# A change to a kernel

A Trainium2 kernel in Tile. Each change is traced through the code before it is run; then its result is given, and at the end why.

## The inputs

From the reference program:

~~~python
kernel_name = 'mk_flamingo_gated_d2_seqx_r4_202b23'
~~~

The reference program's inputs, by name, type and shape:

~~~text
x: float32 [16, 256, 256]
ctx_1024: float32 [16, 77, 256]
fside_BxSxS2_0: float32 [16, 256, 77]
mask_BxSxS2_ik1: int32 [16, 256, 77]
g_xattn: float32 [2]
g_ffn: float32 [2]
L0_xattn_ln1_g: float32 [256]
L0_xattn_ln1_b: float32 [256]
L0_xattn_ln2_g: float32 [256]
L0_xattn_ln2_b: float32 [256]
L0_xattn_Wq: float32 [256, 1024]
L0_xattn_Wkv: float32 [256, 2048]
L0_xattn_Wo: float32 [1024, 256]
L0_ffn_router_w: float32 [8, 256]
L0_ffn_expert_weights: float32 [8, 256, 256]
L1_xattn_wq_k: float32 [256, 256]
L1_xattn_wq_b: float32 [256]
L1_xattn_wk_k: float32 [256, 256]
L1_xattn_wk_b: float32 [256]
L1_xattn_wv_k: float32 [256, 256]
L1_xattn_wv_b: float32 [256]
L1_xattn_wo_k: float32 [256, 256]
L1_xattn_wo_b: float32 [256]
L1_ffn_Wq: float32 [256, 512]
L1_ffn_Wk: float32 [256, 512]
L1_ffn_Wv: float32 [256, 512]
L1_ffn_Wqa: float32 [256, 64]
L1_ffn_Wqb: float32 [64, 512]
L1_ffn_Wka: float32 [256, 64]
L1_ffn_Wkb: float32 [64, 512]
L1_ffn_Wg1a: float32 [256, 16]
L1_ffn_Wg1b: float32 [16, 512]
L1_ffn_bg1: float32 [512]
L1_ffn_Wg2a: float32 [256, 16]
L1_ffn_Wg2b: float32 [16, 512]
L1_ffn_bg2: float32 [512]
L1_ffn_We: float32 [256, 4]
L1_ffn_Wga: float32 [256, 64]
L1_ffn_Wgb: float32 [64, 512]
L1_ffn_norm_w: float32 [64]
L1_ffn_Wo: float32 [512, 256]
~~~

## The kernel

This version passes the check below. Parts that the changes do not touch are left out, as marked.

~~~python
from contextlib import ExitStack
import numpy as np
import concourse.bass as bass
import concourse.tile as tile
from concourse import mybir
from concourse._compat import with_exitstack
from concourse.masks import make_identity
F32 = mybir.dt.float32
I32 = mybir.dt.int32
AF = mybir.ActivationFunctionType
ALU = mybir.AluOpType
AX = mybir.AxisListType
PSUM = bass.MemoryType.PSUM
P = 128
B, S, D = 16, 256, 256
# ... lines 16 to 26 left out
    def __init__(self, tc, engine, tied=True):
        self.tc, self.engine, self.tied = tc, engine, tied
# ... lines 29 to 33 left out
def flamingo_kernel(tc: tile.TileContext, t, out):
    nc = tc.nc
    with tc.tile_pool(name="flag", bufs=1) as fp:
        check = {n: fp.tile(shape, F32, tag=n, name=n) for n, shape in (
            ("esum", [P, 2 * S]), ("rsum", [P, S]), ("most", [P, 2 * B]), ("uneven", [P, B]),
            ("gates", [P, 2 * B]), ("second", [P, 16]), ("logs", [P, 2 * B]),
# ... lines 40 to 48 left out
def layers(ctx: ExitStack, tc: tile.TileContext, t, out, check):
# ... lines 50 to 63 left out
    def load_w(name, rows, cols, pool=cp):
        w = pool.tile([P, rows // P, cols], F32, tag=name, name=name)
        src = t[name].rearrange("(k p) f -> p k f", p=P)
        step = min(rows // P, max(1, (1 << 20) // (P * cols * 4)))
        for k in range(0, rows // P, step):
            nc.sync.dma_start(out=w[:, k:k + step, :], in_=src[:, k:k + step, :])
# ... lines 70 to 112 left out
        before, offs = (ws1.tile(shape, F32, tag=n, name=n) for n, shape in (
            ("before", [P, 5, 32]), ("offs", [P, 2, 2, 8])))
# ... lines 115 to 123 left out
    ident = const("ident", [P, P])
    make_identity(nc, ident)
# ... lines 126 to 139 left out
    def layernorm(dst, src, p, n):
# ... lines 141 to 143 left out
        for i in range(n):
            dve3.bn_stats(bst[:p, i, :], src[:, i, :])
            dve3.bn_aggr(mv[:p, i, :], bst[:p, i, :])
        rsqrt_eps(rstd[:p, :n], mv[:p, :n, 1], 1.0, n, p)
        for i in range(n):
            dve3.tensor_scalar(dst[:, i, :], src[:, i, :], mv[:p, i, 0:1], rstd[:p, i:i + 1],
                                    ALU.subtract, ALU.mult)
    def moments(src, p=P, n=2, by_act=False):
# ... lines 152 to 154 left out
        for i in range(n):
            dve.bn_stats(bst[:p, i, :], src[:, i, :])
# ... lines 157 to 168 left out
    def normed(dst, src, mv, rs, p=P, n=2):
        for i in range(n):
            act.activation(dst[:, i, :], src[:, i, :], AF.Identity, bias=rs[:p, 1, i:i + 1],
# ... lines 172 to 177 left out
    def softmax_last(pool, tag, src, shape):
        a = shape[1]
        mx = st.tile([P, a], F32, tag=tag + "mx", name=tag + "mx")
        dve3.tensor_reduce(mx, src, AX.X, ALU.max)
        e = pool.tile(shape, F32, tag=tag, name=tag)
        dve3.tensor_tensor(e, src, bc(mx, shape, 2), ALU.subtract)
# ... lines 184 to 200 left out
    NK, KC = S + S2, 111
    def stage0():
        with ExitStack() as sx:
# ... lines 204 to 208 left out
            def bank(name):
                return pss.tile([P, 512], F32, tag="ps", name=name)
# ... lines 211 to 218 left out
            def keys_values(b):
                kvT[b] = w2.tile([P, 2, NK], F32, tag="kvT", name="kvT")
                for k in range(2):
                    ps = bank("tr")
                    for i in range(2):
                        nc.tensor.transpose(ps[:, i * P:(i + 1) * P], xn[b][:, i, k * P:(k + 1) * P], ident)
                    nc.tensor.transpose(ps[:, S:NK], cn[b][:, 0, k * P:(k + 1) * P], ident[:S2, :S2])
# ... lines 226 to 269 left out
            def values(b, m, i, p, den):
# ... lines 271 to 273 left out
                for j in range(2):
                    ps = bank("pT")
                    for c in range(3):
                        nc.tensor.transpose(ps[:KC, c * P:(c + 1) * P], p[:, j, c * KC:(c + 1) * KC], ident)
                    src = ps[:KC, :3 * P].rearrange("p (c q) -> p c q", c=3)
                    if j == 0:
                        nc.scalar.copy(pT[:, j], src)
                    else:
                        nc.vector.tensor_copy(pT[:, j], src)
# ... lines 283 to 291 left out
            def project(b):
                for i in range(2):
                    oT = w2.tile([P, 8, P], F32, tag="oT", name="oT")
                    for h in range(2):
                        ps = bank("oT")
                        for m in range(4):
                            nc.tensor.transpose(ps[:, m * P:(m + 1) * P],
                                                o[b][:, i, (4 * h + m) * P:(4 * h + m + 1) * P], ident)
# ... lines 300 to 325 left out
    class Route:
# ... lines 327 to 335 left out
        def norm(self, b):
            self.xn[b] = ws1.tile([P, 2, D], F32, tag=f"rxn{b % 2}", name="rxn")
            normed(self.xn[b], xs[b], *self.mv.pop(b))
        def turn(self, b, bank, portion=None):
# ... lines 340 to 347 left out
            for k in range(2):
                for i in range(2):
                    pe.transpose(ps[:, (2 * k + i) * P:(2 * k + i + 1) * P], xn[:, i, k * P:(k + 1) * P], ident)
            act.copy(xnT, ps.rearrange("p (k s) -> p k s", k=2))
        def logits(self, b, bank):
            ps, xnT = bank("rt"), self.xnT.pop(b)
# ... lines 354 to 362 left out
        def exps(self, b):
            z = self.ps.pop(b)[:, :, :8]
# ... lines 365 to 385 left out
        def weigh(self, b):
            (h1, h2), (m2, den) = self.hs[b], self.m2.pop(b)
# ... lines 388 to 404 left out
        def weighted(self, b):
            if b < 0:
                return []
            w, add, xn = self.e.pop(b), self.add.pop(b), self.xn.pop(b)
# ... lines 409 to 423 left out
        def place(self, b):
            (_, h1, h2), ps, count = self.hs.pop(b), self.ps.pop(b), check["rows"][:, b // 8]
            base = st.tile([P, 2, 2, 8], F32, tag="base", name="base")
            at = st.tile([P, 2, 2, 2, 8], F32, tag="at", name="at")
            row = st.tile([P, 2, 2, 2], F32, tag="row", name="row")
# ... lines 429 to 443 left out
        def next_gather(self):
            if not self.gathers:
                return
            b, i, k = self.gathers.pop(0)
# ... lines 448 to 463 left out
    def stage0_fast():
        with ExitStack() as sx:
# ... lines 466 to 469 left out
                return pairs.tile([P, 2, 512], F32, tag="ps", name=name)
            def bank(name):
                return pair(name)[:, 0, :]
# ... lines 473 to 486 left out
            def normed_y(b):
                y[b] = w1.tile([P, 2, D], F32, tag="y", name="y")
                normed(y[b], xs[b], *mvs.pop((b, "x")))
            def normed_all(b):
                xn[b] = w1.tile([P, 2, D], F32, tag="xn", name="xn")
                normed(xn[b], y.pop(b), *mvs.pop((b, "y")))
                if b in c_new:
                    n = c_count(c_new[b])
                    cn[b] = w1.tile([P, 1, D], F32, tag="cn", name="cn")
                    normed(cn[b][:n], cs[b][:n].unsqueeze(1), *mvs.pop((b, "c")), n, 1)
            def turn(b):
# ... lines 498 to 501 left out
                for k in range(2):
                    ps = both[:, k, :]
                    for i in range(2):
                        pe.transpose(ps[:, i * P:(i + 1) * P], xn[b][:, i, k * P:(k + 1) * P], ident)
                    if n:
                        pe.transpose(ps[:, S:S + n], cn[b][:n, 0, k * P:(k + 1) * P], ident[:n, :n])
# ... lines 508 to 528 left out
            def all_values(b, turns=lambda *a: None, between=()):
# ... lines 530 to 546 left out
                for c in range(2):
# ... lines 548 to 552 left out
                    if between:
                        between.pop(0)()
# ... lines 555 to 569 left out
            def scores(b, g):
                x_qk = qk.pop((b, g))
# ... lines 572 to 639 left out
            def warm(src, n):
                ps = bank("warm")
                for _ in range(n):
                    pe.matmul(ps[:, :D], ones, src, start=True, stop=True)
# ... lines 644 to 714 left out
            return pss.tile([P, 512], F32, tag="ps", name=name)
# ... lines 716 to 722 left out
    def w3_load(name, shape, src=None):
        x = c3(name, shape)
        src = t[src or name]
        weights.append((x, src if len(src.shape) == len(shape) else src.rearrange("(k p) f -> p k f", p=P)))
# ... lines 727 to 735 left out
    def load_weights(n):
        for x, src in weights[:n]:
            nc.sync.dma_start(out=x, in_=src)
# ... lines 739 to 741 left out
    def normed_T(pool, bank, xn):
        xnT = pool.tile([P, 2, S], F32, tag="xnT", name="xnT")
        ps = bank("tr")
        for k in range(2):
            for i in range(2):
                nc.tensor.transpose(ps[:, (2 * k + i) * P:(2 * k + i + 1) * P], xn[:, i, k * P:(k + 1) * P], ident)
        nc.scalar.copy(xnT, ps.rearrange("p (k s) -> p k s", k=2))
        return xnT
    def stage1():
        with ExitStack() as sx:
# ... lines 752 to 754 left out
            def bank(name):
                return pss.tile([P, 512], F32, tag="ps", name=name)
            def route(b):
# ... lines 758 to 760 left out
                ps = bank("rt")
# ... lines 762 to 805 left out
    def stage2():
        with ExitStack() as sx:
# ... lines 808 to 811 left out
            def bank(name):
                return pss.tile([P, 512], F32, tag="ps", name=name)
            def prepare(b):
# ... lines 815 to 825 left out
                for k in range(2):
                    nc.tensor.transpose(ps[:, k * S2:(k + 1) * S2], cs[b][:, k * P:(k + 1) * P], ident[:S2, :S2])
# ... lines 828 to 873 left out
            def values(b, i, pg, den, v):
                pT = w2.tile([S2, 16, P], F32, tag="pT", name="pT")
                for g in range(4):
                    ps = bank("pT")
                    for j in range(4):
                        nc.tensor.transpose(ps[:S2, j * P:(j + 1) * P], pg[:, 4 * g + j, :], ident)
                    src = ps[:S2, :].rearrange("p (j q) -> p j q", j=4)
                    if g == 3:
                        nc.vector.tensor_copy(pT[:, 4 * g:4 * g + 4, :], src)
                    else:
                        nc.scalar.copy(pT[:, 4 * g:4 * g + 4, :], src)
# ... lines 885 to 893 left out
                for k in range(2):
                    nc.tensor.transpose(ps[:, k * P:(k + 1) * P], o[:, k * P:(k + 1) * P], ident)
# ... lines 896 to 915 left out
    def stage1_fast(keep, prep, bank):
        with ExitStack() as sx:
# ... lines 918 to 923 left out
                return psx.tile([P, 512], F32, tag="ps", name=name)
# ... lines 925 to 935 left out
            def mask(b):
                mk = mks.pop(b)
# ... lines 938 to 974 left out
            def turned(u):
                x, _, e, lo, hi = place_of(u)
                ps = own_bank("xT")
                for i in range(lo, hi):
                    for k in range(2):
                        pe.transpose(ps[:, (2 * (i - lo) + k) * P:(2 * (i - lo) + k + 1) * P],
                                     xin[x][:, i, k * P:(k + 1) * P], ident)
# ... lines 982 to 984 left out
            def expert(u):
                x, half, e, lo, hi = place_of(u)
                ps, xt = own_bank("ex"), xT.pop(u)
# ... lines 988 to 997 left out
            last = B - 1
            half = 8 * per
            def weighted():
                for x in route.weighted(last):
                    x()
            weighted = []
            def weigh_rows(n):
                if n == 0:
                    weighted.extend(route.weighted(last))
                weighted[n]()
            steps = {0: [(route.ranks, last - 1, bank)], 1: [(route.place, last - 1), (route.stats, last)],
                     3: [(route.norm, last)], 5: [(route.turn, last, bank)], 6: [(route.logits, last, bank)],
                     7: [(route.exps, last)], 8: [(route.choose, last)], 9: [(route.weigh, last)],
                     10: [(route.ranks, last, bank), (weigh_rows, 0)], 11: [(weigh_rows, 1), (route.place, last)],
# ... lines 1012 to 1015 left out
            for n in range(4):
                steps.setdefault(2 + n, []).append((route.scatter, last - 1, n))
                steps.setdefault(13 + n, []).append((route.scatter, last, n))
# ... lines 1019 to 1044 left out
    class Prepare:
# ... lines 1046 to 1054 left out
        def norm(self, b):
            self.xn[b] = self.pool.tile([P, 2, D], F32, tag="xn", name="xn")
            normed(self.xn[b], xs[b], *self.mv.pop(b))
# ... lines 1058 to 1062 left out
        def turn(self, b):
            x, ps = self.xn.pop(b), self.bank("tr")
            xnT = self.xnT[b] = self.pool.tile([P, 2, S], F32, tag="xnT", name="xnT")
            for k in range(2):
                for i in range(2):
                    pe.transpose(ps[:, (2 * k + i) * P:(2 * k + i + 1) * P], x[:, i, k * P:(k + 1) * P], ident)
            act.copy(xnT, ps.rearrange("p (k s) -> p k s", k=2))
        def queries(self, b):
            xnT, ps = self.xnT.pop(b), self.bank("q")
# ... lines 1072 to 1078 left out
    def stage2_fast(prep, bank, begin):
        with ExitStack() as sx:
# ... lines 1081 to 1091 left out
            def scores(b, c):
# ... lines 1093 to 1101 left out
                if c == 0:
                    gpx[b] = bank("gpx")
                    act.copy(gpx[b][:S2, :S], gps.pop(b))
# ... lines 1105 to 1109 left out
            def values(b, c):
# ... lines 1111 to 1114 left out
                for lo, x in ((0, pgs.pop((b, c))), (S, es.pop((b, c)))):
# ... lines 1116 to 1124 left out
            def outputs(b, c):
                ps, rd = ods.pop((b, c))
# ... lines 1127 to 1130 left out
            def project(b):
                ps, x = bank("proj"), oT.pop(b)
# ... lines 1133 to 1176 left out
    def stage3():
        with ExitStack() as sx:
# ... lines 1179 to 1181 left out
            def bank(name):
                return pss.tile([P, 512], F32, tag="ps", name=name)
            def tokens(i):
                return slice(i * P, (i + 1) * P)
            def prepare(b):
# ... lines 1187 to 1189 left out
                low = w2.tile([P, 2, S], F32, tag="low", name="low")
                for c in range(2):
                    ps = bank("low")
# ... lines 1193 to 1195 left out
                    if c == 0:
                        nc.vector.tensor_copy(low[:, c, :], ps[:, :S])
                    else:
                        nc.vector.tensor_scalar(low[:, c, :], ps[:, :S], vec[:, V_ONE:V_ONE + 1], None, ALU.add)
                ps = bank("rt")
                for i in range(2):
                    for k in range(2):
                        nc.tensor.matmul(ps[:, 4 * i:4 * i + 4], xnT[:, k, tokens(i)], we3[:, k, :],
# ... lines 1204 to 1210 left out
                for i in range(2):
                    nc.tensor.transpose(ps[:4, i * P:(i + 1) * P], hot[:, i, :], ident)
                    nc.tensor.transpose(ps[:4, (2 + i) * P:(3 + i) * P], rw[:, i, :], ident)
# ... lines 1214 to 1216 left out
                for i in range(2):
                    nc.tensor.matmul(same[:, tokens(i)], hT[:, 0, tokens(i)], hT[:, 0, tokens(i)],
# ... lines 1219 to 1232 left out
                for i in range(2):
                    ps = bank("v")
                    for k in range(2):
                        nc.tensor.matmul(ps, xnT[:, k, tokens(i)], wv3[:, k, :], start=k == 0, stop=k == 1)
                    nc.scalar.copy(v[:, i, :], ps)
                    ps = bank("k2")
                    nc.tensor.matmul(ps, low[64:P, 0, tokens(i)], lbk[64:P, :], start=True, stop=True)
# ... lines 1240 to 1251 left out
                    for n, (lo, hi) in enumerate(((64, 81), (96, 113), (0, 64))):
                        ps = bank("z")
                        nc.tensor.matmul(ps, low[lo:hi, 1, tokens(i)], lbg[lo:hi, :], start=True, stop=True)
# ... lines 1255 to 1264 left out
                return b, xnT, low, em, am, v, k2, gk, gw, o
            def factors(m, n, xnT, low, em, k2, gk):
# ... lines 1267 to 1273 left out
                else:
                    for i in range(2):
                        nc.tensor.transpose(kq[:, tokens(i)], k2[:, i, cols], ident)
                    nc.tensor.matmul(kq[:, S:], lbk[:64, cols], low[:64, 0, :], start=True, stop=True)
# ... lines 1278 to 1321 left out
            def finish(b, gw, o):
# ... lines 1323 to 1332 left out
                for i in range(2):
                    ps = bank("oT")
                    for m in range(4):
                        nc.tensor.transpose(ps[:, m * P:(m + 1) * P], o[:, i, m * P:(m + 1) * P], ident)
# ... lines 1337 to 1346 left out
            for u in range(B):
                b, xnT, low, em, am, v, k2, gk, gw, o = ahead
                ready, done = None, []
                for m in range(4):
                    for n in range(2):
                        f = factors(m, n, xnT, low, em, k2, gk)
                        if ready is not None:
                            done.append(products(*ready, am))
                        ready = f
                        if len(done) == 2:
                            values(m - 1, *done, v, o)
                            done = []
                    if m == 0 and ended is not None:
                        finish(*ended)
                    if m == 1 and b + 1 < B:
                        ahead = prepare(b + 1)
                done.append(products(*ready, am))
                values(3, *done, v, o)
                ended = b, gw, o
            finish(*ended)
    def stage3_fast(early_bank):
        with ExitStack() as sx:
            w0 = w1 = sx.enter_context(tc.tile_pool(name="f3w0", bufs=1, side="right", reuse_waits="tile"))
            pss = None
            def of(b):
                return w1 if b % 2 else w0
            def bank(name):
                return pss.tile([P, 512], F32, tag="ps", name=name) if pss else early_bank(name)
            def tokens(i):
                return slice(i * P, (i + 1) * P)
            def matmul(*a, **k):
                tc.keep_in_program_order(nc.tensor.matmul(*a, **k))
            def transpose(*a):
                tc.keep_in_program_order(nc.tensor.transpose(*a))
            halves = w1.tile([P, P], F32, tag="halves", name="halves")
            nc.sync.dma_start(out=halves, in_=t["halves"])
            lbg2 = w1.tile([P, 512], F32, tag="lbg2", name="lbg2")
            nc.sync.dma_start(out=lbg2[:64], in_=t["lbg"][64:P, :])
            nc.sync.dma_start(out=lbg2[64:], in_=t["lbg"][:64, :])
            low2 = w1.tile([64, P], F32, tag="low2", name="low2")
            wo = w1.tile([P, 4, D], F32, tag="wo", name="wo")
            hots = [w1.tile([P, 2, 4], F32, tag=f"hot{n}", name=f"hot{n}") for n in range(2)]
            xn, xnT, low, lg, hT, em, am, lowd = {}, {}, {}, {}, {}, {}, {}, {}
            v, gw, u_, oT = {}, {}, {}, {}
            mvs = {}
            def bias(b):
                pool.tensor_tensor(xs[b], xs[b], bc(gbo, [P, 2, D], 1), ALU.add)
            def stats(b):
                mvs[b] = moments(xs[b])
            def norm(b):
                x = xn[b] = w0.tile([P, 2, D], F32, tag="xn", name="xn")
                mv, rs = mvs.pop(b)
                for i in range(2):
                    dve.tensor_scalar(x[:, i, :], xs[b][:, i, :], mv[:, i, 0:1], rs[:, 0, i:i + 1],
                                      ALU.subtract, ALU.mult)
            def norm_ahead(b):
                xn[b] = w0.tile([P, 2, D], F32, tag="xn", name="xn")
                normed(xn[b], xs[b], *mvs.pop(b))
            def turn(b):
                xnT[b] = of(b).tile([P, 2, S], F32, tag="xnT", name="xnT")
                ps = bank("tr")
                for k in range(2):
                    for i in range(2):
                        transpose(ps[:, (2 * k + i) * P:(2 * k + i + 1) * P], xn[b][:, i, k * P:(k + 1) * P], ident)
                act3.copy(xnT[b], ps.rearrange("p (k s) -> p k s", k=2))
            def turn_ahead(b):
                xnT[b] = of(b).tile([P, 2, S], F32, tag="xnT", name="xnT")
                turned_squares(xnT[b], xn[b], range(16))
            def lows(b):
                low[b] = of(b).tile([P, 2, S], F32, tag="low", name="low")
                ps = bank("low")
                for c in range(2):
                    for k in range(2):
                        matmul(ps[:, c * S:(c + 1) * S], la[:, k, c * P:(c + 1) * P], xnT[b][:, k, :],
                                         start=k == 0, stop=k == 1)
                dve3.tensor_copy(low[b][:, 0, :], ps[:, :S])
                dve3.tensor_scalar(low[b][:, 1, :], ps[:, S:], vec[:, V_ONE:V_ONE + 1], None, ALU.add)
                lowd[b] = of(b).tile([P, S], F32, tag="lowd", name="lowd")
                nc.sync.dma_start(out=lowd[b][64:], in_=low[b][:64, 1, :])
                if b > 0:
                    for r in range(0, 64, 32):
# ... lines 1428 to 1443 stand in the diff
                dve.reciprocal(den, den)
            def route(b):
                e, shape = e_.pop(b), [P, 2, 4]
                dve.tensor_tensor(e, e, bc(den_.pop(b), shape, 2), ALU.mult)
                m, q, c = (st.tile(x, F32, tag=n, name=n) for n, x in (("em", [P, 2]), ("eq", shape), ("ec", [P, 2])))
                dve.tensor_reduce(m, e, AX.X, ALU.max)
                first = bc(prio[:, 4:], shape, 1)
                dve.tensor_tensor(q, e, bc(m, shape, 2), ALU.is_equal)
                dve.tensor_tensor(q, q, first, ALU.mult)
                dve.tensor_reduce(c, q, AX.X, ALU.max)
                dve.tensor_tensor(q, q, bc(c, shape, 2), ALU.is_equal)
                dve.tensor_tensor(hots[b % 2], q, e, ALU.mult)
            def gates(b, i):
                if i == 0:
                    lg[b] = of(b).tile([P, 2, 2, 512], F32, tag="lg", name="lg")
                for n, (lo, hi) in enumerate(((64, 81), (96, 113))):
                    ps = bank("z")
                    matmul(ps, low[b][lo:hi, 1, tokens(i)], lbg[lo:hi, :], start=True, stop=True)
                    act3.activation(lg[b][:, i, n, :], ps, AF.Exp, scale=-1.0)
            def all_gates(b):
                lg[b] = of(b).tile([P, 2, 2, 512], F32, tag="lg", name="lg")
                two = psa.tile([P, 2, 512], F32, tag="sc", name="sc")
                one = [bank("z"), bank("z")]
                for i in range(2):
                    for n, (lo, hi) in enumerate(((0, 17), (32, 49))):
                        x, w = (low2[lo:hi, :], lbg2[lo:hi, :]) if i else (low[b][64 + lo:64 + hi, 1, tokens(0)],
                                                                         lbg[64 + lo:64 + hi, :])
                        matmul(two[:, n, :] if i else one[n], x, w, start=True, stop=True)
                act3.activation(lg[b][:, 0, 0, :], one[0], AF.Exp, scale=-1.0)
                act3.activation(lg[b][:, 1], two, AF.Exp, scale=-1.0)
                z_[b, "z"] = one[1]
            def gates_end(b):
                act3.activation(lg[b][:, 0, 1, :], z_.pop((b, "z")), AF.Exp, scale=-1.0)
            def gate_logs(b, i):
                act3.activation(lg[b][:, i], lg[b][:, i], AF.Ln, bias=1.0)
            def steepest(b, i):
                dve3.tensor_reduce(check["gates"][:, 2 * b + i:2 * b + i + 1],
                                        lg[b][:, i].rearrange("p n f -> p (n f)"), AX.X, ALU.max)
            def turn_hot(b):
                ps = bank("hT")
                for i in range(2):
                    transpose(ps[:4, tokens(i)], hots[b % 2][:, i, :], ident)
                z_[b, "hot"] = ps
            def turned_hot(b):
                hT[b] = of(b).tile([4, S], F32, tag="hT", name="hT")
                dve3.tensor_copy(hT[b], z_.pop((b, "hot"))[:4, :S])
            def pairs(b):
                x, both = hT.pop(b), bank("both")
                matmul(both[:, 0:S], x[:, :P], x, start=True, stop=True)
                matmul(both[:, S:3 * P], x[:, P:], x[:, P:], start=True, stop=True)
                em[b] = of(b).tile([P, 2, P], F32, tag="em", name="em")
                dve3.scalar_tensor_tensor(em[b], both.rearrange("p (i s) -> p i s", i=2)[:, :, :P], 0.0, dmask,
                                          ALU.is_gt, ALU.mult)
                am[b] = of(b).tile([P, 384], F32, tag="am", name="am")
                dve3.tensor_tensor(am[b], both[:, :384], amask, ALU.mult)
            def vals(b):
                v[b] = of(b).tile([P, 2, 512], F32, tag="v", name="v")
                for i in range(2):
                    ps = bank("v")
                    for k in range(2):
                        matmul(ps, xnT[b][:, k, tokens(i)], wv3[:, k, :], start=k == 0, stop=k == 1)
                    act3.copy(v[b][:, i, :], ps)
            def outgates(b):
                gw[b] = w2.tile([P, 4, S], F32, tag="gw", name="gw")
                two = [bank("zg"), bank("zg")]
                for i in range(2):
                    for h, (w, x) in enumerate(((lbg[0:64], low[b][0:64, 1, :]), (lbg2[64:], lowd[b][64:]))):
                        m = 2 * i + h
                        matmul(two[h][:, i * S:(i + 1) * S], w[:, m * P:(m + 1) * P], x, start=True, stop=True)
                for h, ps in enumerate(two):
                    e, zs = (w2.tile([P, 512], F32, tag=n, name=n) for n in ("eg", "zs"))
                    act3.activation(e, ps, AF.Exp, scale=-1.0)
                    act3.copy(zs, ps)
                    z_[b, h] = zs, e
            def outgates_end(b, h):
                zs, e = z_.pop((b, h))
                act3.activation(e, e, AF.Ln, bias=1.0)
                act3.activation(e, e, AF.Exp, scale=-1.0)
                pool3.tensor_tensor(gw[b][:, h::2, :], *(x.rearrange("p (m s) -> p m s", m=2) for x in (zs, e)), ALU.mult)
            def place(p):
                b, m = p // 4, p % 4
                return b, m, slice(m * P, (m + 1) * P)
            ee, kq, gq, gz, e2, fq, fk, rd, at, o = {}, {}, {}, {}, {}, {}, {}, {}, {}, {}
            def keys_queries(p):
                b, m, cols = place(p)
                kq[p] = psu.tile([P, 512], F32, tag="kq", name="kq")
                for w, lo in ((wk3, 0), (wq3, S)):
                    for k in range(2):
                        matmul(kq[p][:, lo:lo + S], w[:, k, cols], xnT[b][:, k, :],
                                         start=k == 0, stop=k == 1)
            def decays(p):
                b, m, cols = place(p)
                gq[p] = psu.tile([P, 512], F32, tag="gq", name="gq")
                gz[p] = psu.tile([P, 512], F32, tag="gz", name="gz")
                for n, (ps, mask) in enumerate(((gq[p], dmask), (gz[p], em[b]))):
                    for i in range(2):
                        matmul(ps[:, tokens(i)], lg[b][:, i, n, cols], mask[:, i, :], start=True, stop=True)
                    ee[p, n] = w2.tile([P, 2, S], F32, tag=f"ee{n}", name=f"ee{n}")
                    act3.activation(ee[p, n][:, 0, :], ps[:, :S], AF.Exp)
                    act3.activation(ee[p, n][:, 1, :], ps[:, :S], AF.Exp, scale=-1.0)
            def second(p):
                b, m, cols = place(p)
                matmul(gq[p][:, S:], lbk[:64, cols], low[b][:64, 0, :], start=True, stop=True)
                if b + (m > 0) < B:
                    keys_ahead(*((b + 1, m - 1) if m else (b, 3)), gz[p][:, S:])
                gz.pop(p)
            def keys_ahead(b, m, ps):
                if b not in e2:
                    e2[b] = w2.tile([P, 4, S], F32, tag="e2", name="e2")
                matmul(ps, lbk[64:P, m * P:(m + 1) * P], low[b][64:P, 0, :], start=True, stop=True)
                act3.activation(e2[b][:, m, :], ps, AF.Exp)
            def shares(b):
                ps = bank("den")
                x = e2[b].rearrange("p m (i q t) -> p (m i) q t", i=2, q=4)
                for q in range(4):
                    matmul(ps[32 * q:32 * q + 32, :S], halves[:, 48:80], x[:, :, q, :], start=True, stop=True)
                z_[b, "den"] = ps
            def shares_end(b):
                ps = z_.pop((b, "den"))
                den = w2.tile([P, 8, 32], F32, tag="dens", name="dens")
                dve3.transpose(den.rearrange("p x j -> p (x j)"), ps[:, :S])
                rd[b] = st.tile([P, 8, 2], F32, tag="kden", name="kden")
                flat = rd[b].rearrange("p x j -> p (x j)")
                most = check["second"].rearrange("p (x j) -> p x j", j=2)
                dve3.tensor_tensor(most, most, den[:, :, 0::16], ALU.max)
                dve3.reciprocal(rd[b], den[:, :, 0::16])
                pool3.tensor_tensor(check["rsum"][:, :16], check["rsum"][:, :16], flat, ALU.add)
            def factors(p):
                fk[p, 0] = w2.tile([P, 2, S], F32, tag="f0", name="f0")
                dve3.tensor_tensor(fk[p, 0], kq.pop(p).rearrange("p (w s) -> p w s", w=2), ee.pop((p, 0)),
                                        ALU.mult)
                fq[p, 0] = fk[p, 0][:, 1, :]
                fk[p, 0] = fk[p, 0][:, 0, :]
            def factors_second(p):
                e = ee.pop((p, 1))
                fk[p, 1] = w2.tile([P, S], F32, tag="k1", name="k1")
                b, m, _ = place(p)
                pool3.tensor_tensor(fk[p, 1], e2[b][:, m, :], e[:, 0, :], ALU.mult)
                fq[p, 1] = w2.tile([P, S], F32, tag="q1", name="q1")
                dve3.tensor_tensor(fq[p, 1], gq.pop(p)[:, S:], e[:, 1, :], ALU.mult)
            def products(p, n):
# ... lines 1585 to 1590 stand in the diff
                        matmul(ps[:, j, lo + i * P:hi + i * P], k[r, tokens(i)], q[r, lo:hi],
                                         start=True, stop=True)
                z_[p, n, "sc"] = ps
            def masked(p, n):
                b, m, cols = place(p)
                ps = z_.pop((p, n, "sc"))
                a = w2.tile([P, 2, 384], F32, tag=f"at{n}", name=f"at{n}")
                if n == 0:
                    at[p] = a
                    dve3.tensor_tensor(a, ps[:, :, :384], bc(amask, [P, 2, 384], 1), ALU.mult)
                else:
                    r = rd[b][:, 2 * m:2 * m + 2, :]
                    for lo, hi, i in ((0, S, 0), (S, 3 * P, 1)):
                        for j in range(2):
                            dve3.scalar_tensor_tensor(a[:, j, lo:hi], ps[:, j, lo:hi], r[:, i, j:j + 1],
                                                           am[b][:, lo:hi], ALU.mult, ALU.mult)
                    if p == last - 1:
                        at[p] = a
                        return
                    pool3.tensor_tensor(at[p], at[p], a, ALU.add)
            def values(p, first=True, end=True):
                b, m, cols = place(p)
                if m % 2 == 0:
                    o[b, m // 2] = psu.tile([P, 512], F32, tag="o", name="o")
                ps, a = o[b, m // 2], at[p] if not end else at.pop(p)
                base = m % 2 * S
                for i, (lo, hi, to) in enumerate(((0, S, base), (S, 3 * P, base + P))):
                    for j in range(2):
                        h = slice((2 * m + j) * 64, (2 * m + j + 1) * 64)
                        matmul(ps[64 * j:64 * j + 64, to:base + S], v[b][:, i, h], a[:, j, lo:hi],
                                         start=first and i == 0, stop=end and i == 1)
            sq = {}
            def squares(b, mp):
                if mp == 0:
                    u_[b] = w2.tile([P, 4, S], F32, tag="u", name="u")
                    oT[b] = w2.tile([P, 4, S], F32, tag="oT", name="oT")
                ps = o.pop((b, mp))
                sq[b, mp] = w2.tile([P, 512], F32, tag="sq", name="sq")
                act3.activation(sq[b, mp], ps, AF.Square)
                z_[b, mp, "o"] = ps
            def gated(b, mp):
                ps = z_.pop((b, mp, "o"))
                dve3.tensor_tensor(u_[b][:, 2 * mp:2 * mp + 2, :].rearrange("p m s -> p (m s)"), ps,
                                        gw[b][:, 2 * mp:2 * mp + 2, :].rearrange("p m s -> p (m s)"), ALU.mult)
            def scaled(b, mp, by=pool3, beside=()):
                ps = bank("ms")
                matmul(ps, halves, sq.pop((b, mp)), start=True, stop=True)
                for x in beside:
                    x()
                r = w2.tile([P, 512], F32, tag="r", name="r")
                act3.activation(r, ps, AF.Ln, bias=eps, scale=1.0 / 64,
                                     accum_out=check["logs"][:, 2 * b + mp:2 * b + mp + 1])
                act3.activation(r, r, AF.Exp, scale=-0.5)
                by.tensor_tensor(oT[b][:, 2 * mp:2 * mp + 2, :].rearrange("p m s -> p (m s)"),
                                        u_[b][:, 2 * mp:2 * mp + 2, :].rearrange("p m s -> p (m s)"), r, ALU.mult)
            def project(b):
                ps = bank("proj")
                for i in range(2):
                    for m in range(4):
                        matmul(ps[:, i * D:(i + 1) * D], oT[b][:, m, tokens(i)], wo[:, m, :],
                                         start=m == 0, stop=m == 3)
                dve3.scalar_tensor_tensor(xs[b], ps.rearrange("p (i d) -> p i d", i=2), gate[:, 3:4], xs[b],
                                               ALU.mult, ALU.add)
                nc.sync.dma_start(out=out[b].rearrange("(c p) d -> p c d", p=P), in_=xs[b])
            pp = {}
            def project_part(b, i, h):
                if h == 0:
                    pp[i] = psu.tile([P, 512], F32, tag=("kq", "gq")[i], name=("kq", "gq")[i])
                for m in (2 * h, 2 * h + 1):
                    matmul(pp[i][:, :D], oT[b][:, m, tokens(i)], wo[:, m, :], start=m == 0, stop=m == 3)
                if h == 1:
                    dve3.scalar_tensor_tensor(xs[b][:, i, :], pp[i][:, :D], gate[:, 3:4], xs[b][:, i, :],
                                              ALU.mult, ALU.add)
                    nc.sync.dma_start(out=out[b, tokens(i)], in_=xs[b][:, i, :])
            def warm():
                ps = bank("warm")
                for _ in range(2):
                    matmul(ps, ones, v[B - 1][:, 0, :], start=True, stop=True)
            start = {2: [(turn_hot, 1)]}
            copies = {2: [(turned_hot, 1)]}
            middle = {0: [(lows, 1)], 1: [(all_gates, 1)], 2: [(pairs, 1)], 3: [(scaled, 0, 0)]}
            rest = {0: [(bias, 2)], 1: [(route, 1)], 2: [(steepest, 1, 0), (stats, 2)], 3: [(steepest, 1, 1), (turn_ahead, 2)]}
            late = {1: [(scaled, -1, 1)], 2: [(project, -1)], 3: [(vals, 1)]}
            behind_mask = {0: [(route_logits, 1)]}
            by_rows = {0: [(outgates, 0)], 1: [(gates_end, 1)]}
            logs = {0: [(route_sums, 1), (outgates_end, 0, 0)], 1: [(outgates_end, 0, 1), (gate_logs, 1, 0)], 2: [(gate_logs, 1, 1), (norm_ahead, 2)]}
            def run(steps, p):
                for f, d, *a in steps.get(p % 4, ()):
                    if 0 <= p // 4 + d < B:
                        f(p // 4 + d, *a)
            for x in free:
# ... lines 1682 to 1688 stand in the diff
                yield
            psu = sx.enter_context(tc.tile_pool(name="f3psu", bufs=1, space=PSUM, side="right", reuse_waits="tile"))
            keys_queries(0)
            for f, *a in ((turn_hot, 0), (turned_hot, 0), (stats, 1), (pairs, 0), (norm, 1), (steepest, 0, 0),
                          (steepest, 0, 1)):
                f(*a)
            yield
            w1 = sx.enter_context(tc.tile_pool(name="f3w1", bufs=1, reuse_waits="tile"))
            w2 = sx.enter_context(tc.tile_pool(name="f3w2", bufs=2, reuse_waits="tile"))
            psa = sx.enter_context(tc.tile_pool(name="f3psa", bufs=1, space=PSUM, reuse_waits="tile"))
            pss = sx.enter_context(tc.tile_pool(name="f3ps", bufs=2, space=PSUM, reuse_waits="tile"))
            last = 4 * B
            decays(0)
            for m in range(0, 3, 2):
                ps = bank("k2")
                for n in range(m, min(m + 2, 3)):
                    keys_ahead(0, n, ps[:, n % 2 * S:n % 2 * S + S])
            second(0)
            factors(0)
            factors_second(0)
            dve3.tensor_scalar(wo, wo3, vec[:, V_NW:V_NW + 1], None, ALU.mult)
            def summed(p):
                values(p - 1)
                if p % 2 == 0:
                    squares((p - 1) // 4, (p - 1) % 4 // 2)
            for p in range(last):
                if p == 0:
                    turn(1)
                run(start, p)
                if p % 4 == 0:
                    shares(p // 4)
                if 0 < p:
                    masked(p - 1, 1)
                run(copies, p)
                if p % 4 == 0:
                    shares_end(p // 4)
                if 1 < p and p % 2 == 1:
                    gated((p - 2) // 4, (p - 2) % 4 // 2)
                if p + 1 < last:
                    keys_queries(p + 1)
                run(middle, p)
                run(rest, p)
                if p + 1 < last:
                    decays(p + 1)
                run(late, p)
                products(p, 0)
                masked(p, 0)
                run(behind_mask, p)
# ... lines 1737 to 1743 stand in the diff
                    second(p + 1)
                    factors_second(p + 1)
                run(logs, p)
                products(p, 1)
                if 0 < p and not inside:
                    summed(p)
            b, p = B - 1, last - 1
            values(p, end=False)
            masked(p, 1)
            project_part(b, 0, 0)
            values(p, first=False)
            ends = Verdict()
            ends.part("esum", "most", "uneven", "second", "rows")
            squares(b, 1)
            gated(b, 1)
            ends.part("rsum", "gates", "rsum2", "rsum0")
            scaled(b, 1, dve3, [lambda: project_part(b, 1, 0), warm])
            for i in range(2):
                project_part(b, i, 1)
            ends.part("logs")
            ends.end(bank("verdict"))
    class Verdict:
        bounds = {"esum": E_MOST, "rsum": R_MOST, "most": E_MOST, "uneven": 0.5, "second": E_MOST, "logs": E_MOST,
                  "gates": G_MOST, "rows": ROWS + 0.5, "rsum2": R_MOST, "rsum0": R_MOST}
        def __init__(self):
            self.r, self.n = st.tile([P, 10], F32, tag="vr", name="vr"), 0
        def part(self, *names):
            for name in names:
                r = self.r[:, self.n:self.n + 1]
                dve.tensor_reduce(r, check[name], AX.XY if name == "rows" else AX.X, ALU.max)
                dve.tensor_scalar(r, r, self.bounds[name], None, ALU.is_lt)
                self.n += 1
        def end(self, ps):
            r = self.r
            assert self.n == len(self.bounds)
            dve.tensor_reduce(r[:, 0:1], r, AX.X, ALU.min)
            dve.tensor_scalar(r[:, 0:1], r[:, 0:1], 0.0, None, ALU.is_equal)
            pe.matmul(ps[0:1, 0:1], r[:, 0:1], ones[:, 0:1], start=True, stop=True)
            dve.tensor_copy(check["bad"], ps[0:1, 0:1])
    if fast:
        with tc.tile_pool(name="ctx_side", bufs=1) as keep, tc.tile_pool(name="f12w2", bufs=2) as keep2:
            prep = Prepare(keep, keep2, shared_bank)
            stage1_fast(keep, prep, shared_bank)
            s1.close()
            last_stage = stage3_fast(shared_bank)
            next(last_stage)
            stage2_fast(prep, shared_bank, last_stage)
            next(last_stage)
        s_banks.close()
        for _ in last_stage:
            pass
    else:
        stage1()
        s1.close()
        stage2()
        s12.close()
        stage3()
def _arrays(i):
    f = {k: np.asarray(v) for k, v in i.items()}
    z = np.zeros
    def cols(v):
        return v.reshape(-1, P).T
    one = z((P, 1), np.float32)
    one[[80, 112]] = 1.0
    vec = np.concatenate(
        [cols(f["L0_xattn_ln1_g"]), cols(f["L0_xattn_ln1_b"]), cols(f["L0_xattn_ln2_g"]), cols(f["L0_xattn_ln2_b"]),
         cols(f["L1_xattn_wq_b"]), cols(f["L1_xattn_wk_b"]),
         np.concatenate([f["L1_ffn_norm_w"]] * 2)[:, None], one,
         np.broadcast_to(np.stack([f["g_xattn"][0], f["g_ffn"][0], f["g_xattn"][1], f["g_ffn"][1]]), (P, 4))], axis=1)
    la = np.concatenate([f["L1_ffn_Wqa"], f["L1_ffn_Wka"], f["L1_ffn_Wga"], f["L1_ffn_Wg1a"], z((D, 1), np.float32),
                         f["L1_ffn_We"], z((D, 11), np.float32), f["L1_ffn_Wg2a"], z((D, 16), np.float32)], axis=1)
    lbk = np.concatenate([f["L1_ffn_Wqb"], f["L1_ffn_Wkb"]], axis=0)
    lbg = np.concatenate([f["L1_ffn_Wgb"], f["L1_ffn_Wg1b"], f["L1_ffn_bg1"][None], z((15, 512), np.float32),
                          f["L1_ffn_Wg2b"], f["L1_ffn_bg2"][None], z((15, 512), np.float32)], axis=0)
    r = np.arange(P)
    s, u, h = r[:, None], r[None, :], r[None, :64]
    chunk = (s // 64 == u // 64) & (s <= u)
    rest = (s > h) & (s < 64)
    dmask = np.stack([np.concatenate([chunk, rest, s > u], axis=1),
                      np.concatenate([chunk, rest, s <= u], axis=1)], axis=1)
# ... lines 1824 to 1860 left out
~~~

## The check

Each version is built for the chip and then run in the instruction-level simulator with its race detector on. The run must end, and the outputs must be finite and agree with the reference within bounds. A version can fail by a data race, a semaphore race, a deadlock, NaN or inf, wrong values, a read of memory that it has not written, or a refusal by the build. The simulator fills memory that was never written with NaN and refuses most reads of bytes that still belong to an earlier tile. Tile gives a tile its slot at its first write; tiles of one tag take their slots in the order in which the code first writes them, while other ready work may be reordered; a deadlock over slots is found when the kernel is built.

## Change 1, to the kernel above

~~~diff
--- before.py
+++ after.py
@@ -1428,16 +1428,21 @@
                         dve3.tensor_scalar(low2[r:r + 32, :], ps[64 + r:96 + r, S + P:],
                                            vec[64 + r:96 + r, V_ONE:V_ONE + 1], None, ALU.add)
             e_, den_, z_ = {}, {}, {}
+            def route_rows(b, ps):
+                for i in range(2):
+                    transpose(ps[:, 64 * i:64 * i + 64], low[b][64:P, 1, tokens(i)], ident[64:P, 64:P])
+                z_["rt"] = ps
             def route_logits(b):
-                ps = bank("rt")
-                for i in range(2):
-                    transpose(ps[:, 64 * i:64 * i + 64], low[b][64:P, 1, tokens(i)], ident[64:P, 64:P])
-                src = ps[:, :P].rearrange("p (i e) -> p i e", i=2)[:, :, 17:21]
+                ps = z_.pop("rt")
+                src = ps.rearrange("p (i e) -> p i e", i=2)[:, :, 17:21]
                 mx = st.tile([P, 2], F32, tag="emx", name="emx")
                 dve.tensor_reduce(mx, src, AX.X, ALU.max)
                 e = e_[b] = st.tile([P, 2, 4], F32, tag="e", name="e")
                 dve.tensor_tensor(e, src, bc(mx, [P, 2, 4], 2), ALU.subtract)
                 act.activation(e, e, AF.Exp)
+            def route_first(b):
+                route_rows(b, bank("rt")[:, :P])
+                route_logits(b)
             def route_sums(b):
                 den = den_[b] = st.tile([P, 2], F32, tag="eden", name="eden")
                 dve.tensor_reduce(den, e_[b], AX.X, ALU.add)
@@ -1585,6 +1590,8 @@
                 b, m, cols = place(p)
                 q, k = fq.pop((p, n)), fk.pop((p, n))
                 ps = psa.tile([P, 2, 512], F32, tag="sc", name="sc")
+                if n == 0 and m == 0 and b + 1 < B:
+                    route_rows(b + 1, ps[:, 0, 384:])
                 for lo, hi, i in ((0, S, 0), (P, S, 1)):
                     for j in range(2):
                         r = slice(64 * j, 64 * j + 64)
@@ -1682,7 +1689,7 @@
                 x.tied = True
             yield
             for group in (((bias, 0), (stats, 0)), ((norm, 0),), ((turn, 0),), ((lows, 0),), ((gates, 0, 0),),
-                          ((gate_logs, 0, 0), (route_logits, 0)), ((route_sums, 0), (gates, 0, 1)),
+                          ((gate_logs, 0, 0), (route_first, 0)), ((route_sums, 0), (gates, 0, 1)),
                           ((route, 0), (vals, 0), (gate_logs, 0, 1), (bias, 1))):
                 for f, *a in group:
                     f(*a)
@@ -1737,7 +1744,7 @@
                 if p + 1 < last:
                     factors(p + 1)
                 run(by_rows, p)
-                inside = p % 4 in (1, 2) and p + 1 < last
+                inside = p % 4 > 0 and p + 1 < last
                 if inside:
                     summed(p)
                 if p + 1 < last:
~~~

### Trace

1. The hunks, in order.
- Hunk 1: the two router transposes leave `route_logits` for `route_rows(b, ps)`, which stores its PSUM view in `z_["rt"]`. `route_logits` pops it and drops the `[:, :P]` slice. `route_first` runs both on `bank("rt")[:, :P]`.
- Hunk 2: `products(p, 0)` with m == 0 and b + 1 < B calls `route_rows(b + 1, ps[:, 0, 384:])` on the `psa` tile of tag "sc", shape [128, 2, 512] fp32, two banks, bufs=1.
- Hunk 3: the prologue calls `route_first` for b = 0.
- Hunk 4: `inside` also holds for p % 4 == 3, so `summed(p)` (`values`, `psu` tag "o", `at`) moves ahead of `products(p, 1)`.

2. Shapes and indices of hunk 1. The view passed in is [128, 128] in both calls: `[:, :P]` and columns 384:512 of bank 0. The `rearrange` with i=2 gives [128, 2, 64], and `17:21` selects the `We` rows: 64 + 17 = 81 to 84 of `low[b][:, 1]`, after the 16 `Wg1a` columns and one zero column in `la`. Transpose i has input [64, 128] from partition 64, identity `ident[64:P, 64:P]` from partition 64, and output [128, 64] fp32 at columns 384:448 or 448:512. Each output lies inside one bank. All 128 columns of the view are written before the reduce.

3. The dictionary. Prologue: `route_first(0)` stores and pops "rt". In the loop, `behind_mask = {0: [(route_logits, 1)]}` runs at p % 4 == 0 when p // 4 + 1 < 16. `route_rows` is called under the same condition. p = 0: store for b = 1, pop. p = 28: b = 8. p = 56: b = 15. p = 60: b + 1 = 16, neither runs. `low[b + 1]` is written by `middle = {0: [(lows, 1)]}`, earlier in the same trip than `products(p, 0)`, so the input exists.

4. Do the transposes overlap the scores? The score matmuls write `ps[:, j, lo + i * P:hi + i * P]`: columns 0:256 for (0, S, 0) and 256:384 for (P, S, 1). `masked` reads `ps[:, :, :384]`. The router block sits at 384:512, disjoint from both.

5. Does `start=True` on the scores spoil the router block? The Trainium skill, "PSUM — Partial Sum Buffer", states that a first matmul clears the written-bits of the bank, not the data, and that unwritten bytes stay readable by VectorE. Nothing accumulates onto columns 384:512. The score matmuls all carry `start=True, stop=True` and overwrite. The values survive to the reduce.

6. TensorE neighbours of the added instructions. The issue order into the "sc" tile at p = 0 is now:
- T0: rows 64:128, bank 0, columns 384:448, partitions 0:128.
- T1: rows 64:128, bank 0, columns 448:512, partitions 0:128.
- M(i=0, j=0): `k[r, tokens(0)]` with `r = slice(0, 64)`, rows 0:64, bank 0, columns 0:256, partitions 0:128.
- M(0, 1): rows 64:128, bank 1.
- M(1, 0): rows 0:64, bank 0.
- M(1, 1): rows 64:128, bank 1.

Before the change the tile had one row tile per bank: j = 0 to bank 0 and j = 1 to bank 1. `outgates` (`two[h]`) and `all_gates` keep the same separation. Now T1, from row tile 64, is directly followed by M(0, 0), from row tile 0, into the same bank and the same four quadrants.

7. What orders T1 before M(0, 0)? A data dependency: the columns 448:512 and 0:256 are disjoint, so there is no write-after-write on bytes. The inputs differ too: `low[b + 1]` and `ident` against `fk[p, 0]` and `fq[p, 0]`. Those come from `factors(p)`, issued in the previous trip, so a wait on them says nothing of T1's completion. Program order: `tc.keep_in_program_order` fixes the queue order. Tile serializes same-bank pairs of two engines, but gives two TensorE instructions queue order only, which does not cover different row tiles. The Trainium skill, "TensorE: Matmul & The Clock Gate", states that matmuls start and end in program order, yet matmuls in distinct row groups run concurrently, a few nanoseconds apart. In-order completion therefore does not keep the two write streams apart. The PSUM page warns that different row tiles may not access one bank at the same time, that software must synchronize them, and that two such writes into one bank and quadrant raise the collision error. All six instructions use a 64-row tile, the same tiling mode. No printed line puts a wait between T1 and M(0, 0). This is an unordered pair of writes to one PSUM bank, first present at p = 0.

8. Lifetime of the "sc" slot. Readers of the tile from `products(p, 0)`: `masked(p, 0)`, then the reduce and subtract in `route_logits`, all on VectorE and all issued before `products(p, 1)` takes the tag again. The Exp works on `e` in SBUF. The next tile's first write waits for those reads, and none of them needs that tile. No stale read and no slot cycle. The subtract has one PSUM tensor input, `src`, with `mx` in SBUF, which is legal.

9. Removed `bank("rt")` in the loop. The `pss` rotation (bufs=2) loses one tile at p % 4 == 0. Banks held across steps: "den" is released in `shares_end` at the top of that trip, and "hT" in `turned_hot` at the top of the trips with p % 4 == 2. `one[0]` and `one[1]` of `all_gates` come at p % 4 == 1, then `scaled(-1, 1)` takes "ms", which needs `one[0]`, freed by the Exp in `all_gates`. The "zg" pair of `outgates` is read at once. Slot assignment shifts by one, and every holder still has its reader issued in time. PSUM use does not grow.

10. Hunk 4, p = 3. `summed(3)` calls `values(2)`: m = 2 is even, so `o[0, 1]` is allocated on tag "o" with bufs=1. The previous tile `o[0, 0]` was read by `squares(0, 0)` in `summed(2)` and by `gated(0, 0)` at the top of p = 3, both before the new position. `at[2]` is complete after `masked(2, 1)`, also at the top of p = 3. Tag "at0" has two slots: `at[2]` and `at[3]`, the latter from `masked(3, 0)`. The count is unchanged, since `summed(3)` came after `masked(3, 0)` before as well. p is odd, so no `squares`. At p = 63, p + 1 < 64 fails, so `summed(63)` stays at the end, where `at[62]` is set by the `p == last - 1` branch later than needed? `masked(62, 1)` has p = 62, while last - 1 = 63, so it takes the normal add. The tail is unaffected.

11. Neighbours of the moved `values(p - 1)`. Its matmuls contract over all 128 rows and write the "o" bank by column halves, between `by_rows` and `second(p + 1)`, which writes "gq" and "gz". Those are different tiles and banks. `v[b]` lives in `of(b)`, and `vals(b + 1)` at p % 4 == 3 writes the other pool. This hunk only advances work whose inputs are ready.

12. Weighing. Indices, written-bits, slots and the moved `summed` all close. The one open fault is step 7: transposes from row tile 64:128 followed without a wait by a matmul from row tile 0:64 into bank 0 of "sc". The pair exists on every schedule, at p = 0, 4, and so on to 56. The forecast is a PSUM bank conflict reported as a race. The remaining chance of a pass rests on Tile or the `reuse_waits` option adding a wait that the printed lines do not show.

Verdict before the run: it fails with a data race (chance of passing: 27 in 100).

### Result

The version failed with a data race.

~~~text
PsumBankConflict: PSUM bank conflict (core 0): PE WRITE(sc_11478) and the earlier PE WRITE(sc_11478) both use PSUM bank 0, partitions 0-31, and nothing orders them: the earlier instruction is PE instruction #5187 and engine PE is only synchronized with PE instructions through #5181. PSUM collision: two Tensor Engine matmuls from different row tiles (stationary operands at SBUF partitions 64 and 0, tiling mode 64x128) write the same PSUM bank quadrant (partitions 0-127 and 0-127) without ordering. The PE array runs different row tiles of one tiling mode concurrently; on trn2 this is NRT error 1004 (PSUM_COLLISION) at 4 or more fp32 columns per matmul and silently wrong sums at 1-2 columns.
Prior Instruction I-11480 :  PE Matmult out=[dt.float32@sc_11478_set+448:[[1024, 128], [1, 64]]] in=[dt.float32@ident_172_set+8256:[[128, 64], [1, 64]], dt.float32@low_11453_set+33152:[[512, 64], [1, 128]]] start_tensor_calc=True stop_tensor_calc=True is_transpose=True tile_size=(64, 128) tile_position=(64, 0) 
Current Instruction I-11481 :  PE Matmult out=[dt.float32@sc_11478_set:[[1024, 128], [1, 256]]] in=[dt.float32@f0_11423_set+256:[[512, 64], [1, 256]], dt.float32@f0_11423_set:[[512, 64], [1, 128]]] start_tensor_calc=True stop_tensor_calc=True tile_size=(64, 128) tile_position=(0, 0) 
~~~

## Trying a fix

Step 7 found this fault. I-11480 is the second router transpose (sc+448, tile_position (64, 0)) and I-11481 the first score matmul (tile_position (0, 0)), both in bank 0. Passing `ps[:, 0, 384:]` set it off; the block belongs in bank 1, whose scores (j = 1) also use rows 64:128.

~~~diff
--- before.py
+++ after.py
@@ -1592,5 +1592,5 @@
                 ps = psa.tile([P, 2, 512], F32, tag="sc", name="sc")
                 if n == 0 and m == 0 and b + 1 < B:
-                    route_rows(b + 1, ps[:, 0, 384:])
+                    route_rows(b + 1, ps[:, 1, 384:])
                 for lo, hi, i in ((0, S, 0), (P, S, 1)):
                     for j in range(2):
~~~

With j = 1 in bank 1, transposes and scores there all come from row tile 64, so queue order suffices, and bank 0 receives only row tile 0. Columns 384:512 stay clear of the scores, the view keeps its shape, and no slot is added. The remaining risk is a fault hidden behind the first one, in the longer life of the "sc" tile or in the `summed` moved at p % 4 == 3; the printed order shows none, so a pass is likely. Chance of passing: 88 in 100.

The patched version passed the check.

The pass confirms the message's pair is gone; it does not isolate the moved `summed` or the lost `bank("rt")` tile, which no run tested alone, and the patched version was not run on a chip. The patch cures the fault: each bank of "sc" again has one row tile in `products`. It adds no wait and gives up no part of the change. No other printed place needs the same mending.

## Why change 1 failed

The rule that decides is in the Trainium skill, "PSUM — Partial Sum Buffer": different row tiles may not write one bank quadrant at once, and software must order them. Before the change the router transposes wrote their own tile, `bank("rt")`, which no score matmul shared. A chip would be harmed by the failing version: that page reports the collision error from 4 fp32 columns per matmul (not run).

The trace in hindsight. The forecast was right, by the real cause. Steps 6 and 7 decided it, and the result settles step 12's doubt: no wait lay between T1 and M(0, 0).

Step 7's "issued in the previous trip" does not hold at p = 0, where `factors(0)` is issued before the loop; its conclusion does not depend on this.

The patched version, which keeps the other hunks, showed no second fault in the simulator.

To carry over. When a matmul or transpose with operands on part of the partitions is moved into spare columns of a PSUM bank already in use, compare its operand start partition with that of the other TensorE writers of that bank, not only the neighbouring ones. Different row tiles of one tiling mode whose outputs share a quadrant of that bank need separate banks, or a wait or an explicit drain between them, even with disjoint columns.
